# A change to a kernel

A Trainium2 kernel in Tile. Each change is traced through the code before it is run; then its result is given, and at the end why.

## The inputs

From the reference program:

~~~python
kernel_name = 'mk_seq_postln_d4_jaxref_r4_6b13e6'
~~~

The reference program's inputs, by name, type and shape:

~~~text
L0_attn_x: float32 [2, 1024, 1024]
L0_attn_Wqk_w: float32 [256, 1024]
L0_attn_Wqk_b: float32 [256]
L0_attn_Wv_w: float32 [128, 1024]
L0_attn_Wv_b: float32 [128]
L0_attn_Wo_w: float32 [1024, 128]
L0_attn_Wo_b: float32 [1024]
L0_ffn_up: float32 [16, 64, 256]
L0_ffn_down: float32 [16, 256, 64]
L0_ffn_perm: int32 [1024]
L1_attn_conv_w: float32 [3, 1024, 768]
L1_attn_conv_b: float32 [768]
L1_attn_wq: float32 [256, 16, 64]
L1_attn_bq: float32 [16, 64]
L1_attn_wk: float32 [256, 16, 64]
L1_attn_bk: float32 [16, 64]
L1_attn_wv: float32 [256, 16, 64]
L1_attn_bv: float32 [16, 64]
L1_attn_wo: float32 [16, 64, 256]
L1_attn_bo: float32 [256]
L1_attn_proj_w: float32 [256, 1024]
L1_attn_proj_b: float32 [1024]
L1_ffn_weight: float32 [1024, 1024]
L1_ffn_bias: float32 [1024]
L1_ffn_gate_w: float32 [8, 1024]
L1_ffn_in_channel_scale: float32 [8, 1024]
L1_ffn_out_channel_scale: float32 [8, 1024]
L2_attn_in_proj_w: float32 [1024, 4096]
L2_attn_conv_w: float32 [2048, 4]
L2_attn_conv_b: float32 [2048]
L2_attn_x_proj_w: float32 [96, 2048]
L2_attn_dt_proj_w: float32 [2048, 64]
L2_attn_dt_bias: float32 [2048]
L2_attn_A_log: float32 [2048, 16]
L2_attn_D_param: float32 [2048]
L2_attn_out_proj_w: float32 [1024, 2048]
L2_attn_dt_ln_w: float32 [64]
L2_attn_B_ln_w: float32 [16]
L2_attn_C_ln_w: float32 [16]
L2_ffn_w_packed: int32 [1024, 512]
L2_ffn_w_scales: float32 [1024, 8]
L2_ffn_perm: int32 [1024]
L2_ffn_bias: float32 [1024]
L3_attn_Wqkv: float32 [1024, 768]
L3_attn_bqkv: float32 [768]
L3_attn_Wo: float32 [256, 1024]
L3_attn_bo: float32 [1024]
L3_ffn_base_W: float32 [1024, 1024]
L3_ffn_base_b: float32 [1024]
L3_ffn_router_W: float32 [15, 1024]
L3_ffn_router_b: float32 [15]
L3_ffn_A: float32 [8, 16, 1024]
L3_ffn_B: float32 [8, 1024, 16]
L3_ffn_expert_map: int32 [15]
~~~

## The kernel

This version passes the check below. Parts that the changes do not touch are left out, as marked.

~~~python
import math
from contextlib import ExitStack
import concourse.bass as bass
import concourse.tile as tile
from concourse import mybir
from concourse.masks import make_identity
F = mybir.dt.float32
I = mybir.dt.int32
R = mybir.dt.float32r
AF = mybir.ActivationFunctionType
ALU = mybir.AluOpType
AX = mybir.AxisListType
PSUM = bass.MemoryType.PSUM
DRAM = bass.MemoryType.DRAM
P = 128
B = 2
S = 1024
D = 1024
NT = S // P
KD = D // P
HALF = 512
WB = 8
class Net:
    def __init__(self, ctx, tc, ins, out):
# ... lines 25 to 27 left out
        self.wp = ctx.enter_context(tc.tile_pool(name="wp", bufs=WB))
        self.bp = ctx.enter_context(tc.tile_pool(name="bp", bufs=2))
        self.sp = ctx.enter_context(tc.tile_pool(name="sp", bufs=3))
        self.pp = ctx.enter_context(tc.tile_pool(name="pp", bufs=8, space=PSUM))
        self.dp = ctx.enter_context(tc.tile_pool(name="dp", bufs=1, space=DRAM))
# ... lines 33 to 39 left out
        self.ident = c.tile([P, P], F, name="ident")
# ... lines 41 to 43 left out
        self.one = c.tile([P, 1], F, name="one")
# ... lines 45 to 47 left out
    def nm(self, s):
        self.count += 1
        return f"{s}_{self.count}"
    def ps(self):
        return self.pp.tile([P, HALF], F, tag="ps", name=self.nm("ps"))
    def small(self, shape, tag, dtype=F):
        return self.sp.tile(shape, dtype, tag=tag, name=self.nm(tag))
    def w(self, src=None, rows=P):
        t = self.wp.tile([P, 1024], F, tag="w", name=self.nm("w"))
        if src is not None:
            n = src.shape[-1]
            self.nc.sync.dma_start(t[:rows, :n], src)
        return t
    def param(self, pool, name, shape, dtype=F):
        t = pool.tile(shape, dtype, name=self.nm(name))
        self.nc.sync.dma_start(t, self.i[name])
        return t
    def row(self, name):
        t = self.bp.tile([P, D], F, tag="row", name=self.nm("row"))
        self.nc.sync.dma_start(t, self.i[name].partition_broadcast(P))
        return t
    def evac(self, out, in_):
        self.evacs += 1
        if self.evacs % 2:
            self.nc.vector.tensor_copy(out, in_)
        else:
            self.nc.scalar.copy(out, in_)
    def mm(self, out, pairs):
        n = len(pairs)
        for j, (lhsT, rhs) in enumerate(pairs):
            self.nc.tensor.matmul(out, lhsT, rhs, start=j == 0, stop=j == n - 1)
    def xcols(self, k, t0, n):
        return self.xT[:, k, 1 + t0 : 1 + t0 + n]
    def load_x(self, b):
        for tt in range(NT):
            self.nc.sync.dma_start(self.x[:, tt, :], self.i["x"][b, tt * P : (tt + 1) * P, :])
            self.to_xT(tt)
    def to_xT(self, tt):
        nc = self.nc
        for g in range(2):
            p = self.ps()
            for j in range(4):
                k = 4 * g + j
                nc.tensor.transpose(p[:, j * P : (j + 1) * P], self.x[:, tt, k * P : (k + 1) * P], self.ident)
            self.evac(
                self.xT[:, 4 * g : 4 * g + 4, 1 + tt * P : 1 + (tt + 1) * P],
                p.rearrange("p (k t) -> p k t", k=4),
            )
    def add_row(self, row):
        for tt in range(NT):
            self.nc.gpsimd.tensor_tensor(self.x[:, tt, :], self.x[:, tt, :], row, ALU.add)
    def add_x(self, tt, half, p):
        xs = self.x[:, tt, half * HALF : (half + 1) * HALF]
        self.nc.vector.tensor_tensor(xs, xs, p, ALU.add)
    def ln(self, tt):
        self.ln_stats(tt)
        self.ln_roots([tt])
        self.ln_scale(tt)
    def ln_stats(self, tt):
        nc = self.nc
        st = self.small([P, 2, 6], "st")
        for h in range(2):
            nc.vector.bn_stats(st[:, h, :], self.x[:, tt, h * HALF : (h + 1) * HALF])
        nc.vector.bn_aggr(self.mv[:, tt, :], st.rearrange("p a b -> p (a b)"))
    def ln_roots(self, tts):
        nc = self.nc
        v, y = [t[:, tts[0] : tts[-1] + 1, 1] for t in (self.mv, self.rs)]
        nc.vector.tensor_scalar(v, v, 1e-5, None, ALU.add)
        self.rsqrt(y, v)
# ... lines 117 to 120 left out
        nc.scalar.activation(y, y, AF.Exp, scale=-0.5)
# ... lines 122 to 126 left out
    def ln_scale(self, tt):
        self.nc.vector.tensor_scalar(
            self.x[:, tt, :], self.x[:, tt, :], self.mv[:, tt, 0:1], self.rs[:, tt, 1:2], ALU.subtract, ALU.mult
        )
    def table(self):
        self.nc.scalar.preload_act_table_set("natural_log_exp_and_others")
    def softmax_rows(self, t, shape, tag):
        nc = self.nc
        p, a, n = shape
        m = self.small([p, a], tag + "m")
        nc.vector.tensor_reduce(m, t, AX.X, ALU.max)
        nc.vector.tensor_tensor(t, t, m.unsqueeze(2).to_broadcast(shape), ALU.subtract)
        nc.scalar.activation(t, t, AF.Exp)
        s = self.small([p, a], tag + "s")
        nc.vector.tensor_reduce(s, t, AX.X, ALU.add)
        r = self.small([p, a], tag + "r")
        nc.vector.reciprocal(r, s)
        nc.vector.tensor_tensor(t, t, r.unsqueeze(2).to_broadcast(shape), ALU.mult)
    def l0(self, b):
        nc, i = self.nc, self.i
        wqkv = [self.w(i["l0_wqkv"][j]) for j in range(3)]
        wo = self.w(i["l0_wo"])
        row = self.row("l0_bo")
# ... lines 150 to 152 left out
        xd, yd = [[self.dp.tile([D, HALF], F, name=self.nm(n)) for _ in range(2)] for n in ("xd", "yd")]
        with self.tc.tile_pool(name=self.nm("l0a"), bufs=1) as lp, self.tc.tile_pool(name=self.nm("l0b"), bufs=2) as tp:
# ... lines 155 to 194 left out
                def scores(g, qt, kh):
                    pss = [self.ps() for _ in range(4)]
                    for j in range(4):
                        r = slice(32 * j, 32 * j + 32)
                        nc.tensor.matmul(
                            pss[j], qT[g][th][r, qt * P : (qt + 1) * P], kT[g][kh][r, :], start=True, stop=True
                        )
                    return pss
# ... lines 203 to 220 left out
            def attend(th, extra):
                steps = [(g, kt) for g in range(2) for kt in range(NT)]
                pss, pts, po = {}, {}, {}
                def scores(n):
                    g, kt = steps[n]
                    pss[n] = [self.ps() for _ in range(4)]
                    for j in range(4):
                        r = slice(32 * j, 32 * j + 32)
                        nc.tensor.matmul(
                            pss[n][j], kT[g][kt // 4][r, kt % 4 * P : (kt % 4 + 1) * P], qT[g][th][r, :],
                            start=True, stop=True,
                        )
                def exps(n):
                    pts[n] = quad("pt")
                    for j, p in enumerate(pss.pop(n)):
                        nc.scalar.activation(pts[n][:, j, :], p, AF.Exp)
# ... lines 237 to 247 left out
                    oT = tp.tile([P, HALF], F, tag="oT", name=self.nm("oT"))
# ... lines 249 to 255 left out
                    on = tp.tile([P, 16, 16], F, tag="on", name=self.nm("on"))
# ... lines 257 to 264 left out
                N = len(steps)
# ... lines 266 to 368 left out
            def at(extra, n, f):
                extra.setdefault(n, []).append(f)
# ... lines 371 to 394 left out
    def l1_attn(self, b):
        nc, i = self.nc, self.i
        row = self.row("l1_projb")
        self.add_row(row)
        with self.tc.tile_pool(name=self.nm("l1a"), bufs=1) as lp, self.tc.tile_pool(name=self.nm("l1s"), bufs=2) as spool:
# ... lines 400 to 412 left out
            bv = self.row("l1_bv")
            qkv = lp.tile([P, 6, S], F, name=self.nm("qkv"))
            def conv(th, co, wt=None):
                w = {}
                def load():
                    w["w"] = [self.w(i["l1_conv"][co, tap]) for tap in range(3)]
                def call(tap, k):
# ... lines 420 to 431 left out
            for co in range(6):
                load, calls = conv(0, co)
# ... lines 434 to 439 left out
            kh = lp.tile([P, 8, HALF], F, name=self.nm("kh"))
            vh = lp.tile([P, 4, D], F, name=self.nm("vh"))
            def heads(th, ws):
                ts = slice(th * HALF, (th + 1) * HALF)
# ... lines 444 to 451 left out
                for tt in range(4):
                    for nh in range(2):
                        ns = slice(nh * HALF, (nh + 1) * HALF)
                        p = self.ps()
                        t0 = th * HALF + tt * P
                        self.mm(p, [(qkv[:, 4 + k, t0 : t0 + P], ws[4 + k][:, ns]) for k in range(2)])
                        nc.vector.tensor_tensor(vh[:, tt, ns], p, bv[:, ns], ALU.add)
            def attend(calls, per):
                units = [(tt, g) for tt in range(4) for g in range(2)]
                sc, st, pts = {}, {}, {}
                calls = list(calls)
                def other(n):
# ... lines 464 to 466 left out
                def scores(n):
# ... lines 468 to 481 left out
                def exps(n):
# ... lines 483 to 490 left out
                    for par in range(2):
                        s = spool.tile([P, 4, P], F, tag="s", bufs=4, name=self.nm("s"))
                        sm = self.small([P, 4], "l1s")
                        for j in range(4):
                            nc.scalar.activation(
                                s[:, j, :], sc[n][par][:, j * P : (j + 1) * P], AF.Exp, bias=nms[par][:, j : j + 1],
                                accum_out=sm[:, j : j + 1],
# ... lines 498 to 500 left out
                def weights(n, par):
                    s, sm = st[n][par]
# ... lines 503 to 505 left out
                def turn(n):
                    pts[n] = []
                    for s, _ in st.pop(n):
                        p = self.ps()
                        for j in range(4):
                            nc.tensor.transpose(p[:, j * P : (j + 1) * P], s[:, j, :], self.ident)
                        pt = spool.tile([P, HALF], F, tag="pt", bufs=4, name=self.nm("pt"))
                        nc.vector.tensor_copy(pt, p)
                        pts[n].append(pt)
# ... lines 515 to 529 left out
                N = len(units)
# ... lines 531 to 549 left out
            def join(th, wt):
# ... lines 551 to 575 left out
            def norm(tt):
                self.ln_scale(tt)
            def line(th, wt):
                calls = []
# ... lines 580 to 591 left out
            with self.tc.manual_schedule():
# ... lines 593 to 596 left out
                calls = []
# ... lines 598 to 601 left out
                wo = loads("l1_wo")
# ... lines 603 to 607 left out
                wo = loads("l1_wo")
# ... lines 609 to 612 left out
    def l1_ffn(self, b):
        nc, i = self.nc, self.i
        row = self.row("l1_fb")
        self.add_row(row)
        with self.tc.tile_pool(name=self.nm("l1f"), bufs=1) as lp, self.tc.tile_pool(name=self.nm("l1t"), bufs=2) as tp:
# ... lines 618 to 625 left out
            def route(th):
                p = self.ps()
                self.mm(p[:8, :], [(gate[:, k, :], self.xcols(k, th * HALF, HALF)) for k in range(KD)])
                lT = tp.tile([8, HALF], F, tag="lT", name=self.nm("lT"))
# ... lines 630 to 640 left out
            def scale_in(tt):
                hi, lo = parts[tt] = [tp.tile([P, KD, P], R, tag=t, name=self.nm(t)) for t in ("hi", "lo")]
                for g in range(2):
# ... lines 644 to 651 left out
                    xs = self.xT[:, ks, 1 + tt * P : 1 + (tt + 1) * P]
# ... lines 653 to 696 left out
    def l2_attn(self, b):
        nc, i = self.nc, self.i
        NCH, N, NR = 16, 16, 64
        NF = NR + 2 * N
        SL = 8 * NCH
        with (
            self.tc.tile_pool(name=self.nm("l2a"), bufs=1) as lp,
            self.tc.tile_pool(name=self.nm("l2q"), bufs=3) as qp,
            self.tc.tile_pool(name=self.nm("l2t"), bufs=2) as tp,
        ):
# ... lines 707 to 718 left out
            wd = [self.w(i["l2_dtw"][j], NR) for j in range(2)]
            w = self.w(i["l2_rep"])
            rep = lp.tile([P, 8, P], R, name=self.nm("rep"))
            nc.scalar.copy(rep.rearrange("p g n -> p (g n)"), w)
            hist = lp.tile([P, NCH, 3], F, name=self.nm("hist"))
            nc.gpsimd.memset(hist, 0.0)
            hst = lp.tile([P, NCH * N], F, name=self.nm("hst"))
            def tmp(tag, bufs=2, n=HALF):
                return tp.tile([P, n], F, tag=tag, bufs=bufs, name=self.nm(tag))
            def dram(tag, shape, dtype=F):
                return [[self.dp.tile(shape, dtype, name=self.nm(tag)) for _ in range(NCH)] for _ in range(2)]
# ... lines 730 to 735 stand in the diff
                late.setdefault(k, []).append((f, args))
            def l2_x(u, c, p):
                xp = tmp("xp", n=HALF + 3)
                nc.scalar.copy(xp[:, 0:3], hist[:, c, :])
                nc.scalar.copy(xp[:, 3:], p)
                nc.scalar.copy(hist[:, c, :], xp[:, HALF:])
                nc.scalar.activation(p, xp[:, 0:HALF], AF.Identity, scale=cw[:, c, 0:1], bias=cb[:, c : c + 1])
                return xp
# ... lines 744 to 755 stand in the diff
                    px[u] = self.ps()
                nc.tensor.matmul(
                    px[u][:NF, :], wx[:, c * NF : (c + 1) * NF], acc, start=c == 0, stop=c == NCH - 1
# ... lines 759 to 776 stand in the diff
                        p[:, tt * NF : (tt + 1) * NF], raw[:NF, tt * P : (tt + 1) * P], self.ident[:NF, :NF]
                    )
                pn = tmp("pn", 1, 4 * NF)
                nc.scalar.activation(pn, p[:, : 4 * NF], AF.Square)
                ss = self.small([P, 4, 3], "ss")
                parts = ((0, NR), (NR, N), (NR + N, N))
                pnv, pv = [t.rearrange("p (t f) -> p t f", f=NF) for t in (pn, p[:, : 4 * NF])]
                for j, (lo, n) in enumerate(parts):
                    nc.vector.tensor_reduce(ss[:, :, j], pnv[:, :, lo : lo + n], AX.X, ALU.add)
                nc.vector.tensor_scalar(ss[:, :, 0:1], ss[:, :, 0:1], 1.0 / NR, 1e-6, ALU.mult, ALU.add)
                nc.vector.tensor_scalar(ss[:, :, 1:3], ss[:, :, 1:3], 1.0 / N, 1e-6, ALU.mult, ALU.add)
                rr = self.small([P, 4, 3], "rr")
                self.rsqrt(rr, ss)
                for tt in range(4):
                    for j, (lo, n) in enumerate(parts):
                        nc.vector.scalar_tensor_tensor(
# ... lines 793 to 798 stand in the diff
                dbc = tp.tile([NF, HALF], F, tag="dbc", bufs=2, name=self.nm("dbc"))
                nc.scalar.copy(dbc, pT[:NF, :])
                bcd = self.dp.tile([2 * N, HALF], F, name=self.nm("bcd"))
                nc.sync.dma_start(bcd[:], dbc[NR:NF, :])
                br, cr = tmp("br"), tmp("cr", 1)
                for t, r0 in ((br, 0), (cr, N)):
                    nc.sync.dma_start(t, bcd[r0 : r0 + N, :].unsqueeze(1).to_broadcast([N, 8, HALF]))
                norms[u] = [dbc, br, cr, None]
            def l2_cr(u):
                norms[u][3] = self.ps()
                nc.scalar.copy(norms[u][3], norms[u][2])
            def l2_dt(u, c, k):
# ... lines 811 to 816 left out
                e, one, lg = tmp("e", 1), tmp("one", 1), tmp("lg", 1)
# ... lines 818 to 842 left out
                def load():
                    t = qp.tile([P, 2, HALF], F, tag="hl", bufs=2, name=self.nm("hl"))
                    for s in range(2):
                        nc.sync.dma_start(
                            t[64 * s : 64 * s + 64], hld[u][c][:, s, :].rearrange("(a r) t -> r a t", a=2)
                        )
                    hl[u, c] = t
# ... lines 850 to 854 left out
            def rows(k):
# ... lines 856 to 887 left out
            def states(k):
                u, c, q, _ = of(k)
# ... lines 890 to 896 left out
            def y_in(k):
                u, c = k // SL, k % SL // 8
                xc, sz = tmp("xs", 1), tmp("zs", 1)
                nc.sync.dma_start(xc, xcd[u][c][:])
                nc.sync.dma_start(sz, szd[u][c][:])
                return xc, sz
            def y_out(k, xc, sz):
                u, c = k // SL, k % SL // 8
                p = py.pop((u, c))
# ... lines 906 to 944 stand in the diff
                    wt = self.w(i["l2_out"][nh, c2])
                    y = self.w()[:, :HALF].rearrange("p (c t) -> p c t", c=2)
                    for cc in range(2):
                        nc.sync.dma_start(y[:, cc, :], yd[u][2 * c2 + cc][:, pr * 2 * P : (pr + 1) * 2 * P])
                    w["w", nh, pr, c2] = wt, y
                def call(nh, pr, c2, cc, t, now):
                    if c2 == 0 and cc == 0:
                        w[nh, pr, t] = self.ps()
                    p = w[nh, pr, t]
                    wt, y = w["w", nh, pr, c2]
                    last = c2 == NCH // 2 - 1 and cc == 1
                    nc.tensor.matmul(
                        p, y[:, cc, t * P : (t + 1) * P], wt[:, cc * HALF : (cc + 1) * HALF],
                        start=c2 == 0 and cc == 0, stop=last,
                    )
                    if last:
                        at(now + 1, self.add_x, 4 * u + 2 * pr + t, nh, p)
                gap = [(None,)] * 6
                return [
                    (
                        lambda v=(nh, pr, c2): load(*v),
                        gap * (c2 == 0) + [(call, nh, pr, c2, cc, t) for cc in range(2) for t in range(2)],
                    )
                    for pr in range(2) for nh in range(2) for c2 in range(NCH // 2)
# ... lines 969 to 995 stand in the diff
                            ahead.pop(0)[1]()
                        if taken < len(todo):
                            batch.append(todo[taken])
                            taken += 1
                    def pe(last=False):
                        while batch and (last or len(batch) > n - 1):
                            f, *args = batch.pop(0)
                            if f:
                                f(*args, k)
                    live = 0 <= k < 2 * SL
                    if 0 <= k + 6 < 2 * SL:
# ... lines 1007 to 1012 left out
                    for m in range(2):
# ... lines 1014 to 1019 left out
                        if k % 2 == 1 and 0 <= k - 2 < 2 * SL:
                            states(k - 2)
                        for f, args in late.pop(k, []):
                            f(*args)
                        pe(True)
                    if 0 <= k - 1 < 2 * SL:
                        times_c(k - 1)
                    if live and k % 8 == 4:
                        v = y_in(k)
                        at(k + 5, lambda k=k, v=v: y_out(k, *v))
# ... lines 1030 to 1065 stand in the diff
            self.wq = self.dp.tile([D, D], F, name=self.nm("wq"))
        idx = self.small([P, 2], "idx", I)
        nc.sync.dma_start(idx, i["l2_perm"][:, c, :])
        sc = self.w()
        for g in range(2):
            nc.sync.dma_start(sc[64 * g : 64 * g + 64, :], i["l2_scales"][2 * c + g].partition_broadcast(64))
        pk = self.w().bitcast(I)
        nc.sync.dma_start(pk, i["l2_packed"][c * P : (c + 1) * P, :])
        for s in range(2):
# ... lines 1075 to 1078 left out
            else:
                nc.vector.tensor_scalar(q, pk, 4, 15, ALU.logical_shift_right, ALU.bitwise_and)
            nc.vector.scalar_tensor_tensor(f, q, 8.0, sc, ALU.subtract, ALU.mult)
            nc.gpsimd.indirect_dma_start(
                out=self.wq[:],
                out_offset=bass.IndirectOffsetOnAxis(ap=idx[:, s : s + 1], axis=0),
# ... lines 1085 to 1183 stand in the diff
            mp = self.param(lp, "l3_map", [NR, 1], I)
            mf = lp.tile([NR, 1], F, name=self.nm("mf"))
            nc.vector.tensor_copy(mf, mp)
            ei = lp.tile([NR, 8, 16], I, name=self.nm("ei"))
            nc.gpsimd.iota(ei, pattern=[[1, 8], [0, 16]], base=0, channel_multiplier=0)
            oh = lp.tile([NR, P], F, name=self.nm("oh"))
            nc.vector.tensor_copy(oh, ei.rearrange("p a b -> p (a b)"))
            nc.vector.tensor_scalar(oh, oh, mf, None, ALU.is_equal)
            before = lp.tile([P, NR, NR], F, name=self.nm("before"))
            nc.gpsimd.memset(before, 1.0)
            nc.gpsimd.affine_select(
# ... lines 1195 to 1243 stand in the diff
                    self.mm(
                        p,
                        [(self.xcols(k, tt * P, P), wt[k][:, ns]) for k in range(KD)]
# ... lines 1247 to 1254 stand in the diff
        for b in range(B):
            net.load_x(b)
# ... lines 1257 to 1266 stand in the diff
    def rows(w, per):
        k, n = w.shape
        return c(w.reshape(k // (per * P), per, P, n).transpose(0, 2, 1, 3).reshape(-1, P, per * n))
    def cols(v):
        return c(v.reshape(-1, P).T)
    o = {"x": c(g("L0_attn_x"))}
    w = g("L0_attn_Wqk_w").reshape(P, 2, D)
    bias = g("L0_attn_Wqk_b").reshape(P, 2)
    w = [w[:, 0], w[:, 1], g("L0_attn_Wv_w")]
    o["l0_wqkv"] = np.concatenate([rows(t.T, 8) for t in w])
# ... lines 1277 to 1331 left out
def kernel(**inputs):
# ... lines 1333 to 1337 left out
    ins = {
# ... lines 1339 to 1346 left out
~~~

## The check

Each version is built for the chip and then run in the instruction-level simulator with its race detector on. The run must end, and the outputs must be finite and agree with the reference within bounds. A version can fail by a data race, a semaphore race, a deadlock, NaN or inf, wrong values, a read of memory that it has not written, or a refusal by the build. The simulator fills memory that was never written with NaN and refuses most reads of bytes that still belong to an earlier tile. Tile gives a tile its slot at its first write; tiles of one tag take their slots in the order in which the code first writes them, while other ready work may be reordered; a deadlock over slots is found when the kernel is built.

## Change 1, to the kernel above

~~~diff
--- before.py
+++ after.py
@@ -730,6 +730,7 @@
             xcd, szd, yd = [dram(t, [P, HALF]) for t in ("xcd", "szd", "yd")]
             dxd = dram("dxd", [32, 4, HALF])
             hld = dram("hld", [P, 2, HALF])
+            ZB = 3
             px, norms, hl, hs, dA, py = {}, {}, {}, {}, {}, {}
             late = {}
             def at(k, f, *args):
@@ -744,12 +745,10 @@
             def l2_taps(c, p, xp):
                 for k in range(1, 4):
                     nc.vector.scalar_tensor_tensor(p, xp[:, k : k + HALF], cw[:, c, k : k + 1], p, ALU.mult, ALU.add)
-            def l2_silu(u, c, p, zo):
+            def l2_silu(u, c, p):
                 acc = tmp("xo")
                 nc.scalar.activation(acc, p, AF.Silu)
-                nc.scalar.activation(zo, zo, AF.Silu)
                 nc.sync.dma_start(xcd[u][c][:], acc)
-                nc.sync.dma_start(szd[u][c][:], zo)
                 return acc
             def l2_px(u, c, acc):
                 if c == 0:
@@ -759,18 +758,15 @@
                 )
             def l2_in(u, c):
                 u0 = u * HALF
-                pz, p = self.ps(), self.ps()
-                for t, m in ((pz, 16), (p, 0)):
-                    w = self.w(i["l2_in"][m + c])
-                    self.mm(t, [(w[:, k * P : (k + 1) * P], self.xcols(k, u0, HALF)) for k in range(KD)])
+                p = self.ps()
+                w = self.w(i["l2_in"][c])
+                self.mm(p, [(w[:, k * P : (k + 1) * P], self.xcols(k, u0, HALF)) for k in range(KD)])
                 xp = l2_x(u, c, p)
-                zo = tmp("zo")
-                nc.scalar.copy(zo, pz)
                 l2_taps(c, p, xp)
-                l2_px(u, c, l2_silu(u, c, p, zo))
+                l2_px(u, c, l2_silu(u, c, p))
             def l2_norm(u):
                 raw = tmp("xo")
-                nc.scalar.copy(raw[:NF, :], px[u][:NF, :])
+                nc.scalar.copy(raw[:NF, :], px.pop(u)[:NF, :])
                 p = self.ps()
                 for tt in range(4):
                     nc.tensor.transpose(
@@ -793,6 +789,8 @@
                             pnv[:, tt, lo : lo + n], pv[:, tt, lo : lo + n], rr[:, tt, j : j + 1],
                             lnw[:, lo : lo + n], ALU.mult, ALU.mult,
                         )
+                return pnv
+            def l2_spread(u, pnv):
                 pT = self.ps()
                 for tt in range(4):
                     nc.tensor.transpose(pT[:NF, tt * P : (tt + 1) * P], pnv[:, tt, :], self.ident)
@@ -906,39 +904,61 @@
                 nc.vector.scalar_tensor_tensor(p, xc, dpar[:, c : c + 1], p, ALU.mult, ALU.add)
                 nc.vector.tensor_tensor(sz, sz, p, ALU.mult)
                 nc.sync.dma_start(yd[u][c][:], sz)
-            def ins(u, k0):
+            def ins(u):
                 def one(u, c):
                     u0 = u * HALF
                     w = {}
                     def load():
-                        for m in (16, 0):
-                            w[m] = self.w(i["l2_in"][m + c])
-                    def call(m, k, now):
+                        w["w"] = self.w(i["l2_in"][c])
+                    def call(k, now):
                         if k == 0:
-                            w[m, 0] = self.ps()
-                        p = w[m, 0]
+                            w["p"] = self.ps()
+                        p = w["p"]
                         nc.tensor.matmul(
-                            p, w[m][:, k * P : (k + 1) * P], self.xcols(k, u0, HALF), start=k == 0, stop=k == KD - 1
+                            p, w["w"][:, k * P : (k + 1) * P], self.xcols(k, u0, HALF), start=k == 0, stop=k == KD - 1
                         )
-                        if k == KD - 1 and m:
-                            def z():
-                                w["z"] = tmp("zo")
-                                nc.scalar.copy(w["z"], p)
-                            at(now + 1, z)
-                        elif k == KD - 1:
+                        if k == KD - 1:
                             def x():
                                 w["x"] = l2_x(u, c, p)
                             at(now + 1, x)
                             at(now + 2, lambda: l2_taps(c, p, w["x"]))
                             def s():
-                                w["s"] = l2_silu(u, c, p, w["z"])
-                                nc.scalar.preload_act_table_set("natural_log_exp_and_others")
+                                w["s"] = l2_silu(u, c, p)
+                                self.table()
                             at(now + 3, s)
                             at(now + 5, lambda: l2_px(u, c, w["s"]))
                             if c == NCH - 1:
-                                at(now + 6, l2_norm, u)
-                    return load, [(call, m, k) for m in (16, 0) for k in range(KD)]
+                                at(now + 6, lambda: at(now + 8, l2_spread, u, l2_norm(u)))
+                    return load, [(call, k) for k in range(KD)]
                 return [one(u, c) for c in range(NCH)]
+            def gates(u):
+                zs = []
+                def one(c):
+                    w = {}
+                    def load():
+                        w["w"] = self.w(i["l2_in"][16 + c])
+                    def call(k, now):
+                        if k == 0:
+                            w["p"] = self.ps()
+                        p = w["p"]
+                        nc.tensor.matmul(
+                            p, w["w"][:, k * P : (k + 1) * P], self.xcols(k, u * HALF, HALF), start=k == 0, stop=k == KD - 1
+                        )
+                        if k == KD - 1:
+                            def z():
+                                zs.append((c, tmp("zo", ZB)))
+                                nc.scalar.copy(zs[-1][1], p)
+                            at(now + 1, z)
+                            if c % 2:
+                                def silu():
+                                    for cc, zo in zs:
+                                        nc.scalar.activation(zo, zo, AF.Silu)
+                                        nc.sync.dma_start(szd[u][cc][:], zo)
+                                    zs.clear()
+                                    self.table()
+                                at(now + 2, silu)
+                    return load, [(call, k) for k in range(KD)]
+                return [one(c) for c in range(NCH)]
             def outs(u):
                 w = {}
                 def load(nh, pr, c2):
@@ -969,27 +989,26 @@
                 ]
             for c in range(NCH):
                 l2_in(0, c)
-            BEFORE = 16
+            BEFORE = 23
             with self.tc.manual_schedule():
-                fill = []
-                for n, (load, calls) in enumerate(ins(1, 0)):
-                    fill.append((load, calls))
                 todo, ahead = [], []
                 def take(units, lead):
                     for n, (load, calls) in enumerate(units):
                         ahead.append((len(todo) - lead, load))
                         todo.extend(calls)
-                take(fill, 20)
+                take(gates(0), 20)
+                take(ins(1), 20)
+                take(gates(1), 20)
                 taken = 0
-                l2_norm(0)
+                at(-BEFORE, lambda: at(4 - BEFORE, l2_spread, 0, l2_norm(0)))
                 for k in range(-BEFORE, 2 * SL + 6):
-                    if -BEFORE <= k < 2 * SL - 16 and k % 8 == 0:
+                    if -16 <= k < 2 * SL - 16 and k % 8 == 0:
                         l2_dt((k + 16) // SL, (k + 16) % SL // 8, k)
                     if k == SL + 12:
                         take(outs(0), 8)
                     if k == -1 or k == SL:
                         l2_cr(max(k, 0) // SL)
-                    n = 4 if k < -1 else 2
+                    n = 5 if k < -1 else 2 + (k % 4 == 0)
                     batch = []
                     for _ in range(n):
                         while ahead and ahead[0][0] <= taken:
@@ -1030,36 +1049,7 @@
                 while late:
                     for f, args in late.pop(min(late)):
                         f(*args)
-            def tail(u, first):
-                if first:
-                    for tt in range(4):
-                        self.ln(4 * u + tt)
-                        self.to_xT(4 * u + tt)
-                    return
-                for nh in range(2):
-                    acc = [self.ps() for _ in range(4)]
-                    for c2 in range(NCH // 2):
-                        w = self.w(i["l2_out"][nh, c2])
-                        y = self.w()
-                        for cc in range(2):
-                            nc.sync.dma_start(y[:, cc * HALF : (cc + 1) * HALF], yd[u][2 * c2 + cc][:])
-                        for cc in range(2):
-                            c = 2 * c2 + cc
-                            for tt in range(4):
-                                nc.tensor.matmul(
-                                    acc[tt],
-                                    y[:, cc * HALF + tt * P : cc * HALF + (tt + 1) * P],
-                                    w[:, cc * HALF : (cc + 1) * HALF],
-                                    start=c == 0,
-                                    stop=c == NCH - 1,
-                                )
-                    for tt in range(4):
-                        self.add_x(4 * u + tt, nh, acc[tt])
-                for tt in range(4):
-                    self.ln(4 * u + tt)
-                    self.to_xT(4 * u + tt)
-            tail(0, True)
-            tail(1, False)
+        return yd[1]
     def l2_dequant(self, c):
         nc, i = self.nc, self.i
         if c == 0:
@@ -1085,99 +1075,16 @@
                 in_=f,
                 in_offset=None,
             )
-    def l2_ffn(self, b):
-        row = self.row("l2_fb")
-        self.add_row(row)
-        wt = [self.w(self.wq[k * P : (k + 1) * P, :]) for k in range(KD)]
-        for tt in range(NT):
-            for nh in range(2):
-                p = self.ps()
-                self.mm(p, [(self.xcols(k, tt * P, P), wt[k][:, nh * HALF : (nh + 1) * HALF]) for k in range(KD)])
-                self.add_x(tt, nh, p)
-            self.ln(tt)
-            self.to_xT(tt)
-    def l3_attn(self, b):
+    def late(self, b, yd):
         nc, i = self.nc, self.i
-        row = self.row("l3_bo")
-        self.add_row(row)
-        wt = [self.w(i["l3_wqkv"][k]) for k in range(KD)]
+        NCH, NR = 16, 15
+        rows = {"l2_fb": self.row("l2_fb"), "l3_bo": self.row("l3_bo")}
         with self.tc.tile_pool(name=self.nm("l3a"), bufs=1) as lp, self.tc.tile_pool(name=self.nm("l3p"), bufs=2) as tp:
             bqk = self.param(lp, "l3_bqk", [P, 4])
             bv = lp.tile([P, 256], F, name=self.nm("bv"))
             nc.sync.dma_start(bv, i["l3_bv"].partition_broadcast(P))
             qk = lp.tile([P, 4, S], F, name=self.nm("qk"))
             v = lp.tile([P, NT, 256], F, name=self.nm("v"))
-            for th in range(2):
-                for m in range(4):
-                    p = self.ps()
-                    self.mm(
-                        p, [(wt[k][:, m * P : (m + 1) * P], self.xcols(k, th * HALF, HALF)) for k in range(KD)]
-                    )
-                    nc.scalar.activation(
-                        qk[:, m, th * HALF : (th + 1) * HALF], p, AF.Identity, bias=bqk[:, m : m + 1]
-                    )
-            for tt in range(NT):
-                p = self.ps()
-                self.mm(p[:, :256], [(self.xcols(k, tt * P, P), wt[k][:, 512:768]) for k in range(KD)])
-                nc.vector.tensor_tensor(v[:, tt, :], p[:, :256], bv, ALU.add)
-            wo = [self.w(i["l3_wo"][k]) for k in range(2)]
-            for th in range(2):
-                pt = lp.tile([P, NT, HALF], F, tag="pt", bufs=2, name=self.nm("pt"))
-                rinv = lp.tile([P, 4], F, tag="rinv", bufs=2, name=self.nm("rinv"))
-                for q in range(4):
-                    t0 = (4 * th + q) * P
-                    mx = self.small([P, 2], "l3mx")
-                    pss = []
-                    for kh in range(2):
-                        p = self.ps()
-                        self.mm(
-                            p,
-                            [(qk[:, m, t0 : t0 + P], qk[:, 2 + m, kh * HALF : (kh + 1) * HALF]) for m in range(2)],
-                        )
-                        nc.vector.tensor_reduce(mx[:, kh : kh + 1], p, AX.X, ALU.max)
-                        pss.append(p)
-                    nm = self.small([P, 1], "l3nm")
-                    nc.vector.tensor_reduce(nm, mx, AX.X, ALU.max, negate=True)
-                    nc.vector.tensor_scalar(nm, nm, 1.0 / 16.0, None, ALU.mult)
-                    pr = tp.tile([P, S], F, tag="pr", name=self.nm("pr"))
-                    for kh in range(2):
-                        nc.scalar.activation(
-                            pr[:, kh * HALF : (kh + 1) * HALF], pss[kh], AF.Exp, bias=nm, scale=1.0 / 16.0
-                        )
-                    sm = self.small([P, 1], "l3sm")
-                    nc.vector.tensor_reduce(sm, pr, AX.X, ALU.add)
-                    nc.vector.reciprocal(rinv[:, q : q + 1], sm)
-                    for g in range(2):
-                        p = self.ps()
-                        for j in range(4):
-                            kt = 4 * g + j
-                            nc.tensor.transpose(p[:, j * P : (j + 1) * P], pr[:, kt * P : (kt + 1) * P], self.ident)
-                        self.evac(
-                            pt[:, 4 * g : 4 * g + 4, q * P : (q + 1) * P], p.rearrange("p (k t) -> p k t", k=4)
-                        )
-                oT = tp.tile([P, 2, HALF], F, tag="oT", bufs=1, name=self.nm("oT"))
-                for m in range(2):
-                    p = self.ps()
-                    self.mm(p, [(v[:, kt, m * P : (m + 1) * P], pt[:, kt, :]) for kt in range(NT)])
-                    self.evac(oT[:, m, :], p)
-                for q in range(4):
-                    tt = 4 * th + q
-                    for nh in range(2):
-                        p = self.ps()
-                        self.mm(
-                            p,
-                            [(oT[:, m, q * P : (q + 1) * P], wo[m][:, nh * HALF : (nh + 1) * HALF]) for m in range(2)],
-                        )
-                        xs = self.x[:, tt, nh * HALF : (nh + 1) * HALF]
-                        nc.vector.scalar_tensor_tensor(xs, p, rinv[:, q : q + 1], xs, ALU.mult, ALU.add)
-                    self.ln(tt)
-                    self.to_xT(tt)
-    def l3_ffn(self, b):
-        nc, i = self.nc, self.i
-        NR = 15
-        row = self.row("l3_fb")
-        self.add_row(row)
-        with self.tc.tile_pool(name=self.nm("l3f"), bufs=1) as lp:
             rw = self.param(lp, "l3_rw", [P, KD, NR])
             rb = lp.tile([P, NR], F, name=self.nm("rb"))
             nc.sync.dma_start(rb, i["l3_rb"].partition_broadcast(P))
@@ -1195,49 +1102,162 @@
                 out=before, in_=before, compare_op=ALU.is_gt, fill=0.0, base=0,
                 pattern=[[1, NR], [-1, NR]], channel_multiplier=0,
             )
-            p = self.ps()
-            for tt in range(NT):
-                self.mm(p[:, tt * NR : (tt + 1) * NR], [(self.xcols(k, tt * P, P), rw[:, k, :]) for k in range(KD)])
-            pr = lp.tile([P, NT, NR], F, name=self.nm("pr"))
-            nc.vector.tensor_tensor(
-                pr,
-                p[:, : NT * NR].rearrange("p (t n) -> p t n", n=NR),
-                rb.unsqueeze(1).to_broadcast([P, NT, NR]),
-                ALU.add,
-            )
-            self.softmax_rows(pr, [P, NT, NR], "l3f")
-            sh = [P, NT, NR, NR]
-            other = pr.unsqueeze(2).to_broadcast(sh)
-            own = pr.unsqueeze(3).to_broadcast(sh)
-            gt = lp.tile(sh, F, name=self.nm("gt"))
-            eq = lp.tile(sh, F, name=self.nm("eq"))
-            for tt in range(NT):
-                nc.vector.tensor_tensor(gt[:, tt], other[:, tt], own[:, tt], ALU.is_gt)
-                nc.vector.tensor_tensor(eq[:, tt], other[:, tt], own[:, tt], ALU.is_equal)
-                nc.vector.tensor_tensor(eq[:, tt], eq[:, tt], before, ALU.mult)
-                nc.vector.tensor_tensor(gt[:, tt], gt[:, tt], eq[:, tt], ALU.add)
-            rank = lp.tile([P, NT, NR], F, name=self.nm("rank"))
-            nc.vector.tensor_reduce(rank, gt, AX.X, ALU.add)
-            nc.vector.scalar_tensor_tensor(pr, rank, 7.5, pr, ALU.is_lt, ALU.mult)
             prT = lp.tile([NR, S], F, name=self.nm("prT"))
-            for th in range(2):
+            hT = lp.tile([P, S], F, name=self.nm("hT"))
+            wb = self.param(lp, "l3_B", [P, D])
+            def stats(tt):
+                self.ln_stats(tt)
+                self.ln_roots([tt])
+            def norm(tt, row=None):
+                self.ln_scale(tt)
+                self.to_xT(tt)
+                if row is not None:
+                    nc.gpsimd.tensor_tensor(self.x[:, tt, :], self.x[:, tt, :], row, ALU.add)
+            def out_proj():
+                for nh in range(2):
+                    acc = [self.ps() for _ in range(4)]
+                    for c2 in range(NCH // 2):
+                        w = self.w(i["l2_out"][nh, c2])
+                        y = self.w()
+                        for cc in range(2):
+                            nc.sync.dma_start(y[:, cc * HALF : (cc + 1) * HALF], yd[2 * c2 + cc][:])
+                        for cc in range(2):
+                            c = 2 * c2 + cc
+                            for tt in range(4):
+                                nc.tensor.matmul(
+                                    acc[tt],
+                                    y[:, cc * HALF + tt * P : cc * HALF + (tt + 1) * P],
+                                    w[:, cc * HALF : (cc + 1) * HALF],
+                                    start=c == 0,
+                                    stop=c == NCH - 1,
+                                )
+                        if nh == 0 and c2 % 2 == 1:
+                            norm(c2 // 2, rows["l2_fb"])
+                    for tt in range(4):
+                        self.add_x(4 + tt, nh, acc[tt])
+            def ffn2(wt, tt):
+                for nh in range(2):
+                    p = self.ps()
+                    self.mm(p, [(self.xcols(k, tt * P, P), wt[k][:, nh * HALF : (nh + 1) * HALF]) for k in range(KD)])
+                    self.add_x(tt, nh, p)
+                stats(tt)
+            def heads(wt, th):
+                for m in range(4):
+                    p = self.ps()
+                    self.mm(
+                        p, [(wt[k][:, m * P : (m + 1) * P], self.xcols(k, th * HALF, HALF)) for k in range(KD)]
+                    )
+                    nc.scalar.activation(
+                        qk[:, m, th * HALF : (th + 1) * HALF], p, AF.Identity, bias=bqk[:, m : m + 1]
+                    )
+            def values(wt, tt):
+                p = self.ps()
+                self.mm(p[:, :256], [(self.xcols(k, tt * P, P), wt[k][:, 512:768]) for k in range(KD)])
+                nc.vector.tensor_tensor(v[:, tt, :], p[:, :256], bv, ALU.add)
+            pts, rinv, prs, oTs, sc = {}, {}, {}, {}, {}
+            def scores(tt):
+                sc[tt] = []
+                for kh in range(2):
+                    p = self.ps()
+                    self.mm(
+                        p,
+                        [(qk[:, m, tt * P : (tt + 1) * P], qk[:, 2 + m, kh * HALF : (kh + 1) * HALF]) for m in range(2)],
+                    )
+                    sc[tt].append(p)
+            def exps(tt):
+                th, q = tt // 4, tt % 4
+                if q == 0:
+                    pts[th] = lp.tile([P, NT, HALF], F, tag="pt", bufs=2, name=self.nm("pt"))
+                    rinv[th] = lp.tile([P, 4], F, tag="rinv", bufs=2, name=self.nm("rinv"))
+                mx = self.small([P, 2], "l3mx")
+                for kh in range(2):
+                    nc.vector.tensor_reduce(mx[:, kh : kh + 1], sc[tt][kh], AX.X, ALU.max)
+                nm = self.small([P, 1], "l3nm")
+                nc.vector.tensor_reduce(nm, mx, AX.X, ALU.max, negate=True)
+                nc.vector.tensor_scalar(nm, nm, 1.0 / 16.0, None, ALU.mult)
+                pr = tp.tile([P, S], F, tag="pr", name=self.nm("pr"))
+                sm = self.small([P, 2], "l3sm")
+                for kh in range(2):
+                    nc.scalar.activation(
+                        pr[:, kh * HALF : (kh + 1) * HALF], sc[tt][kh], AF.Exp, bias=nm, scale=1.0 / 16.0,
+                        accum_out=sm[:, kh : kh + 1],
+                    )
+                del sc[tt]
+                prs[tt] = pr, sm
+            def turn(tt):
+                th, q = tt // 4, tt % 4
+                pr, sm = prs.pop(tt)
+                for g in range(2):
+                    p = self.ps()
+                    for j in range(4):
+                        kt = 4 * g + j
+                        nc.tensor.transpose(p[:, j * P : (j + 1) * P], pr[:, kt * P : (kt + 1) * P], self.ident)
+                    self.evac(
+                        pts[th][:, 4 * g : 4 * g + 4, q * P : (q + 1) * P], p.rearrange("p (k t) -> p k t", k=4)
+                    )
+                r = rinv[th][:, q : q + 1]
+                nc.vector.tensor_tensor(r, sm[:, 0:1], sm[:, 1:2], ALU.add)
+                nc.vector.reciprocal(r, r)
+            def mix(th):
+                oTs[th] = tp.tile([P, 2, HALF], F, tag="oT", bufs=1, name=self.nm("oT"))
+                for m in range(2):
+                    p = self.ps()
+                    self.mm(p, [(v[:, kt, m * P : (m + 1) * P], pts[th][:, kt, :]) for kt in range(NT)])
+                    self.evac(oTs[th][:, m, :], p)
+            def join(wo, tt):
+                th, q = tt // 4, tt % 4
+                for nh in range(2):
+                    p = self.ps()
+                    self.mm(
+                        p,
+                        [(oTs[th][:, m, q * P : (q + 1) * P], wo[m][:, nh * HALF : (nh + 1) * HALF]) for m in range(2)],
+                    )
+                    xs = self.x[:, tt, nh * HALF : (nh + 1) * HALF]
+                    nc.vector.scalar_tensor_tensor(xs, p, rinv[th][:, q : q + 1], xs, ALU.mult, ALU.add)
+                stats(tt)
+            st = {}
+            def route(th):
+                p = self.ps()
+                self.mm(p[:NR, :], [(rw[:, k, :], self.xcols(k, th * HALF, HALF)) for k in range(KD)])
+                lT = tp.tile([NR, HALF], F, tag="lT", bufs=1, name=self.nm("lT"))
+                nc.scalar.copy(lT, p[:NR, :])
                 p = self.ps()
                 for j in range(4):
-                    nc.tensor.transpose(p[:NR, j * P : (j + 1) * P], pr[:, 4 * th + j, :], self.ident)
-                nc.vector.tensor_copy(prT[:, th * HALF : (th + 1) * HALF], p[:NR, :])
-            wa = self.w(i["l3_A"])
-            hT = lp.tile([P, S], F, name=self.nm("hT"))
-            for th in range(2):
+                    nc.tensor.transpose(p[:, j * NR : (j + 1) * NR], lT[:, j * P : (j + 1) * P], self.ident[:NR, :NR])
+                sh = [P, 4, NR]
+                pr = tp.tile(sh, F, tag="rpr", name=self.nm("rpr"))
+                nc.vector.tensor_tensor(
+                    pr, p[:, : 4 * NR].rearrange("p (t n) -> p t n", n=NR), rb.unsqueeze(1).to_broadcast(sh), ALU.add
+                )
+                self.softmax_rows(pr, sh, "l3f")
+                st[th] = pr
+            def rank(th, j):
+                pr = st[th][:, j]
+                sh = [P, NR, NR]
+                other = pr.unsqueeze(1).to_broadcast(sh)
+                own = pr.unsqueeze(2).to_broadcast(sh)
+                gt = tp.tile(sh, F, tag="gt", name=self.nm("gt"))
+                eq = tp.tile(sh, F, tag="eq", name=self.nm("eq"))
+                nc.vector.tensor_tensor(gt, other, own, ALU.is_gt)
+                nc.vector.tensor_tensor(eq, other, own, ALU.is_equal)
+                nc.vector.tensor_tensor(eq, eq, before, ALU.mult)
+                nc.vector.tensor_tensor(gt, gt, eq, ALU.add)
+                rk = self.small([P, NR], "rank")
+                nc.vector.tensor_reduce(rk, gt, AX.X, ALU.add)
+                nc.vector.scalar_tensor_tensor(pr, rk, 7.5, pr, ALU.is_lt, ALU.mult)
+            def experts(wa, th):
                 ts = slice(th * HALF, (th + 1) * HALF)
+                p = self.ps()
+                for j in range(4):
+                    nc.tensor.transpose(p[:NR, j * P : (j + 1) * P], st[th][:, j, :], self.ident)
+                nc.vector.tensor_copy(prT[:, ts], p[:NR, :])
                 p = self.ps()
                 self.mm(p, [(wa[:, k * P : (k + 1) * P], self.xcols(k, th * HALF, HALF)) for k in range(KD)])
                 nc.scalar.mul(hT[:, ts], p, 2.0)
                 p = self.ps()
                 nc.tensor.matmul(p, oh, prT[:, ts], start=True, stop=True)
                 nc.vector.tensor_tensor(hT[:, ts], hT[:, ts], p, ALU.mult)
-            wt = [self.w(i["l3_fw"][k]) for k in range(KD)]
-            wb = self.param(lp, "l3_B", [P, D])
-            for tt in range(NT):
+            def ffn3(wt, tt):
                 for nh in range(2):
                     ns = slice(nh * HALF, (nh + 1) * HALF)
                     p = self.ps()
@@ -1247,8 +1267,71 @@
                         + [(hT[:, tt * P : (tt + 1) * P], wb[:, ns])],
                     )
                     self.add_x(tt, nh, p)
-                self.ln(tt)
+                stats(tt)
+            def done(tt):
+                self.ln_scale(tt)
                 nc.sync.dma_start(self.out[b, tt * P : (tt + 1) * P, :], self.x[:, tt, :])
+            with self.tc.manual_schedule():
+                for tt in range(4):
+                    stats(tt)
+                out_proj()
+                for tt in range(4, 8):
+                    stats(tt)
+                wt = [self.w(self.wq[k * P : (k + 1) * P, :]) for k in range(KD)]
+                for n in range(NT):
+                    ffn2(wt, n)
+                    if n < 4:
+                        norm(4 + n, rows["l2_fb"])
+                    if n >= 1:
+                        norm(n - 1, rows["l3_bo"])
+                wt = [self.w(i["l3_wqkv"][k]) for k in range(KD)]
+                heads(wt, 0)
+                norm(7, rows["l3_bo"])
+                for tt in range(4):
+                    values(wt, tt)
+                heads(wt, 1)
+                for tt in range(4, 8):
+                    values(wt, tt)
+                row = self.row("l3_fb")
+                wo = [self.w(i["l3_wo"][k]) for k in range(2)]
+                wa = self.w(i["l3_A"])
+                wt = [self.w(i["l3_fw"][k]) for k in range(5)]
+                scores(0)
+                for n in range(1, NT + 1):
+                    exps(n - 1)
+                    if n < NT:
+                        scores(n)
+                    if n == 5:
+                        mix(0)
+                    if n >= 6:
+                        join(wo, n - 6)
+                    turn(n - 1)
+                    if n >= 7:
+                        norm(n - 7, row)
+                join(wo, 3)
+                norm(2, row)
+                mix(1)
+                norm(3, row)
+                route(0)
+                for n in range(4):
+                    join(wo, 4 + n)
+                    rank(0, n)
+                    if n >= 1:
+                        norm(4 + n - 1, row)
+                wt += [self.w(i["l3_fw"][k]) for k in range(5, KD)]
+                experts(wa, 0)
+                ffn3(wt, 0)
+                norm(7, row)
+                route(1)
+                for n in range(1, NT):
+                    if n == 4:
+                        experts(wa, 1)
+                    ffn3(wt, n)
+                    if n < 3:
+                        rank(1, 2 * n - 2)
+                        rank(1, 2 * n - 1)
+                    done(n - 1)
+                done(NT - 1)
 def net_kernel(tc, ins, out):
     with ExitStack() as ctx:
         net = Net(ctx, tc, ins, out)
@@ -1257,10 +1340,7 @@
             net.l0(b)
             net.l1_attn(b)
             net.l1_ffn(b)
-            net.l2_attn(b)
-            net.l2_ffn(b)
-            net.l3_attn(b)
-            net.l3_ffn(b)
+            net.late(b, net.l2_attn(b))
 def layouts(g):
     import numpy as np
     c = np.ascontiguousarray
~~~

### Trace

1. The hunks, in order.
 - `ZB = 3` is new in `l2_attn`.
 - `l2_silu` loses `zo`. `l2_in` drops the z half and its w tile and PSUM tile. `l2_norm` pops `px`, returns `pnv`, and its second half becomes `l2_spread`.
 - `ins(u)` keeps only the x half. New `gates(u)` computes the z half with tag `zo`, 3 slots, into `szd`.
 - The driver has `BEFORE = 23`, three `take` calls, and n of 5, 2 or 3.
 - `tail` goes away; `yd[1]` is returned.
 - `l2_ffn`, `l3_attn` and `l3_ffn` become one method, `late`, most of it under `manual_schedule()`. It uses tags w (8 slots), ps (8 banks), row (2), and tp tags pr, oT, lT, rpr, gt, eq.
 - `net_kernel` calls `net.late(b, net.l2_attn(b))`.

2. Filler pacing. `gates(0)`, `ins(1)` and `gates(1)` give 3 x 128 = 384 calls. From k = -23 to -2 there are 22 trips of 5, so 110 calls. From k = -1 on, n averages 2.25.
 - The first 128 calls end near k = 7, call 256 near k = 65, and call 384 near k = 121.
 - `y_in` first runs at k = 4 and needs `szd[0][0]`. Gate 0 ends in the second trip, gate 1 in the fourth, and their silu runs two trips later, near k = -18. That is early enough.
 - For u = 1, `l2_dt(1, 0)` runs at k = 112, while `l2_spread` for u = 1 falls near k = 73. `szd[1][0]` is read at k = 132, after the gates end.
 - `outs(0)` is taken at k = 140, when the list is used up.
 The order of producers and readers holds.

3. Does `l2_spread(0)` precede `l2_dt(0, 0)`? `at(-BEFORE, ...)` runs `l2_norm(0)` at k = -23 and registers the spread at -19. The new guard `-16 <= k` starts `l2_dt` at -16, so `norms[0]` exists by then. `px.pop(u)` returns the same tile that the matmuls wrote.

4. Can `zo` run out of its 3 slots? Each odd c registers `silu` at now + 2, and that clears `zs`. The next even gate ends 8 calls later, at least one trip on, so its z is registered for now + 2 at the earliest and stands behind `silu` in that list. At most two tiles are pending; any others are in their stores. No cycle forms here.

5. `out_proj` PSUM: four `acc` tiles stay open while `norm(c2 // 2, ...)` calls `to_xT`, which takes two more ps tiles, both evacuated at once. Six of 8 banks are live. For nh = 1 the four new `acc` tiles follow the `add_x` reads of the first four. w tiles here are two per c2 and free after their matmuls.

6. `ffn2` loop: `wt` holds all 8 w slots. `ffn2(wt, 4)` needs xT of tile 4, which `norm(4 + n, ...)` wrote at n = 0; `ffn2(wt, 7)` needs `norm(7)` of n = 3. `norm(n - 1, rows["l3_bo"])` rewrites xT of tile n - 1 after its last matmul. `stats(n)` for n >= 4 overwrites `mv` only after the scale of n - 4. The third row tile, `l3_fb`, takes the slot of `l2_fb`, whose last use was at n = 3.

7. The `l3_wqkv` set: 8 new w tiles, needing all 8 `wq` tiles gone. Their last reader is `ffn2(wt, 7)`, earlier on TensorE. `values(wt, 7)` is the last reader of the new set. Then `wo` (2), `wa` (1) and `wt` of `range(5)` (5) make exactly 8 live w tiles.

8. Attention part: `mix(0)` at n = 5 comes after `turn(3)` at n = 4, so `pts[0]` is full. `join(wo, 0)` follows at n = 6 and reads `oTs[0]` and `rinv[0]`, written by `mix(0)` and `turn(0)`. `mix(1)` stands after `join(wo, 3)`, so the single `oT` slot is free in program order. `l3sm` holds one tile from `exps` to `turn` with 3 slots. Nothing waits backwards here.

9. Next come `wt += [self.w(i["l3_fw"][k]) for k in range(5, KD)]`, which is three more tiles of tag w. Which of the 8 slots are free by then? `wo` has its last reader in `join(wo, 7)`, just before, so two slots return. `wt[0..4]` are read by every `ffn3`, the last one at n = 7. `wa` is read by `experts(wa, 0)`, right after, and again by `experts(wa, 1)`, which stands behind `if n == 4:` in the loop. So two slots serve `l3_fw[5]` and `l3_fw[6]`; `l3_fw[7]` needs a third.

10. Who could give that third slot? The candidates:
 - `wa`: released after `experts(wa, 1)`, issued after `ffn3(wt, 0)` to `ffn3(wt, 3)`.
 - `wt[0..4]`, `wt[5]`, `wt[6]`: released after `ffn3(wt, 7)`.
 `ffn3(wt, 0)` runs `for k in range(KD)` over `wt[k][:, ns]`, so its eighth matmul reads `wt[7]`. That matmul waits for the DMA of `l3_fw[7]`, and the DMA waits for a slot whose release lies behind that matmul on TensorE. This code is under `manual_schedule()`, which keeps the matmuls in the order written, so the later one cannot pass. Nine tiles must be live in 8 slots: 8 of `l3_fw` plus `wa`.

11. Could the 9th demand be avoided? `wp` has `bufs=WB` and `WB = 8`; `wb` is a `param` in `lp`, not a w tile; every `self.w` tile has `tag="w"`. The removed `l3_ffn` ran both `th` passes with `wa` before loading the 8 `wt` tiles, and that order is gone.
 Might a scheduler hoist `experts(wa, 1)`? The code order is under `manual_schedule()`. Even with reordering, its ps tiles are first written after the 8 ps tiles of `ffn3` n = 0 to 3. Each of those needs `wt[7]` before it can be read and freed, and they fill all 8 banks. The cycle closes either way.

12. Remaining places, briefly. `route(1)` takes `lT` with one slot after `route(0)` freed it. `rpr` has two slots for th 0 and 1. All four `rank(1, ...)` calls finish at n = 2, before `experts(wa, 1)`. GpSimd ops touch only SBUF. The `late` pools add up to roughly 90 KiB per partition beside about 105 KiB of persistent x, xT, w and row tiles, under the 208 KiB; some constants are in left-out lines, so no exact total can be formed.

13. Weighing: the l2 rearrangement and the data order in `late` look sound. The w pool's demand for nine tiles in eight slots is certain on every schedule and in the first batch. The forecast is a slot deadlock, found when the kernel is built, with `l3_fw[7]` waiting on `wa` or another `l3_fw` tile.

Verdict before the run: it deadlocks (chance of passing: 3 in 100).

### Result

The version deadlocked.

~~~text
DeadlockException: Deadlock detected!
Tile row_3855_16379 (needed by I-16380, InstDMACopy from kernel.py::67) is waiting for a slot of tag 'row' of pool 'bp' (bufs=2); all of that tag's slots are held by row_3011_13031, row_3241_14196.
Tile w_3161_13668 (needed by I-13669, InstDMACopy from kernel.py::59) is waiting for a slot of tag 'w' of pool 'wp' (bufs=8); all of that tag's slots are held by w_3014_13037, w_3015_13039, w_3016_13041, w_3017_13043, w_3018_13045, w_3019_13047, w_3159_13664, w_3160_13666.
If the tiles on a line above must be live at the same time, raise bufs= for their tag or give some of them another tag.
  line 1423, in kernel: with tile.TileContext(nc) as tc:
~~~

## Trying a fix

Steps 9 to 11 found it. w_3161_13668 is `l3_fw[7]`; w_3014 is `wa`, w_3015 to w_3019 are `wt[0..4]`, w_3159 and w_3160 are `wt[5]` and `wt[6]`. The row line follows from it: row_3011, `l3_fb`, waits for its late norms. `wa` must leave tag w.

~~~diff
--- before.py
+++ after.py
@@ -1295,5 +1295,4 @@
                 row = self.row("l3_fb")
                 wo = [self.w(i["l3_wo"][k]) for k in range(2)]
-                wa = self.w(i["l3_A"])
                 wt = [self.w(i["l3_fw"][k]) for k in range(5)]
                 scores(0)
@@ -1319,4 +1318,6 @@
                     if n >= 1:
                         norm(4 + n - 1, row)
+                wa = tp.tile([P, D], F, tag="oT", bufs=1, name=self.nm("wa"))
+                nc.sync.dma_start(wa, i["l3_A"])
                 wt += [self.w(i["l3_fw"][k]) for k in range(5, KD)]
                 experts(wa, 0)
~~~

Tag w now needs exactly the eight `l3_fw` tiles: one slot is free and `wo` returns two. `wa` takes the 4 KiB `oT` slot after `join(wo, 7)`, the last reader of `oTs[1]`, and before `experts(wa, 0)`. No later `oT` tile exists in that pool, and no space is added. PSUM tiles there are short-lived. What remains is a fault that the deadlock hid, such as a wrong value, which the printed order does not suggest. Chance of passing: 88 in 100.

The patched version passed the check.

The run confirms that the build ends and the check passes once `wa` leaves tag `w`; the patched version was not run on a chip. The patch cures the fault for the check. It gives up the early load of `wa`, whose DMA now waits for `join(wo, 7)` just before `experts(wa, 0)`. "`wa` must leave tag w" is too strong: `norm(7, row)`, `route(1)`, its ranks and `experts(wa, 1)` could instead move, in that order, before `ffn3(wt, 0)`. `norm(7, row)` has to move too, because `route(1)` reads the columns of `xT` that it writes. No run tested that order.

## Why change 1 failed

A slot returns only when its tile's last use is done, and a new tile takes one at its first write, so the newest tile of a tag and the earlier tiles of that tag whose last use cannot finish before the newest tile's first write must all fit in its `bufs`. The check's text gives the slot order, and the message says that all slots of the tag are held. Before the change, `wa` had its last reader ahead of the first matmul that reads an `l3_fw` tile, so eight slots were enough.

On a chip. The build stops while the instructions are being ordered, so no program exists and nothing reaches a chip.

The trace in hindsight. The forecast was right. Steps 9 and 10 decided it and hold. The trace did not foresee the `row` line. Step 12's space total rested partly on left-out lines. The patched version keeps the rearranged filler, `out_proj` and attention order of steps 2 to 8, so for the checker those hold together; no run tested them one by one.

To carry over. When separate phases are interleaved under a manual order, take each new tile of a pool tag in turn. Count the earlier tiles of the tag whose last reader cannot be done before the new tile's first write, because of queue order, data or another slot. Add the new tile itself, and compare the sum with the tag's `bufs`. A last reader that only stands later in the code, and waits for nothing that needs the new tile, does not count.
